# A change to a kernel

A Trainium2 kernel in raw Bass. Each change is traced through the code before it is run; then its result is given, and at the end why.

## The inputs

The reference program's inputs, by name, type and shape:

~~~text
x: float32 [4, 1024, 1024]
fside_BxSx1_0: float32 [4, 1024, 1]
cond_2048: float32 [4, 1024]
L0_ffn_G: float32 [1024, 8]
L0_ffn_gate_w: float32 [8, 128, 1024]
L0_ffn_up_w: float32 [8, 128, 1024]
L0_ffn_down_w: float32 [8, 1024, 128]
L0_ffn_lora_A: float32 [8, 16, 1024]
L0_ffn_lora_B: float32 [8, 1024, 16]
~~~

## The kernel

This version passes the check below. Parts that the changes do not touch are left out, as marked.

~~~python
from contextlib import ExitStack
import concourse.bass as bass
from concourse import mybir
ALU = mybir.AluOpType
ACT = mybir.ActivationFunctionType
AX = mybir.AxisListType
F32 = mybir.dt.float32
F16 = mybir.dt.float16
BF16 = mybir.dt.bfloat16
I32 = mybir.dt.int32
U32 = mybir.dt.uint32
U8 = mybir.dt.uint8
P = 128
QUAD = 32
K_TOP = 10240
DVE_COLS = 3072
GUESS = 7.17
SLOPE = 1.3 / 1.92
TINY_SQUARE = 2.0 ** -80
HALF_BIAS = float(127 * 2 ** 22 + 2 ** 22)
TWICE_BIAS = float(254 * 2 ** 23)
TO_WHOLE = 1.5 * 2.0 ** 23
RANGE = 2.0 ** 14
LIFT = 2.0 ** 4
LOWEST_BITS = -8388609
EXPONENT = 0x7F800000
SHIFT = 7
AIM = 28.0
BESIDE = 1.0 + 2.0 ** -21
def build(nc, x, side, cond, G, gate_w, up_w, down_w, lora_A, lora_B, out):
    B, S, H = x.shape
    E, F, _ = gate_w.shape
    R = lora_A.shape[1]
    C = S // P
    HT = H // P
    ROLES = 2
    Q = C * ROLES
    PARTS = 3
    VALS = 4
    NV = C * S
    ACT_COLS = NV - DVE_COLS
    COUNTS = 3
    DVE_CUTS = tuple(range(0, DVE_COLS + 1, S))
    ACT_CUTS = tuple(range(DVE_COLS, NV + 1, ACT_COLS // 4))
    DP, AP = len(DVE_CUTS) - 1, len(ACT_CUTS) - 1
    DVE_COUNTS = COUNTS * DP + 3
    ACT_COUNTS = COUNTS * AP
    SUMS = COUNTS + 3
    NEAR = 4
    BELOW_ORDER = (3, 0, 4, 1, 5, 2, 6, 7)
    OWN = DVE_COLS // S
    T = S * ROLES // P + E - 1
    N1 = 2 * F + R
    NG = F + R
    UP_AT, L_AT = F, 2 * F
    L_HI = F + R
    G_AT = L_HI + 2 * R
    NP = G_AT + F + R
    HALF = H // 2
    NX, NY = 3, 3
    PIECES, NC = 2 * C, 2
    assert F == P and E * R == P and E == 8 and C == 8 and B == 4
    SCALES_AT = {(0, 0): (1, 2), (0, 1): (3,), (1, 1): (4,), (1, 2): (5,), (2, 1): (6,), (2, 2): (7,)}
    SIDE_SUM_AT = (1, 3)
    DIAG_AT = 3
    AIM_AT = {(2, 2): 1, (5, 1): 2, (8, 0): 3, (10, 1): 4}
    DVE_COUNT_AT = {(3, 1): (1, 0), (3, 2): (1, 1), (4, 0): (1, 2), (5, 2): (2, 0), (6, 0): (2, 1),
                    (6, 1): (2, 2), (8, 0): (3, 0), (8, 1): (3, 1), (8, 2): (3, 2)}
    ACT_COUNT_AT = {(3, 1): (1, 0), (3, 2): (1, 1), (3, 3): (1, 2), (4, 1): (1, 3), (5, 3): (2, 0),
                    (6, 1): (2, 1), (6, 2): (2, 2), (6, 3): (2, 3), (8, 2): (3, 0), (8, 3): (3, 1),
                    (9, 1): (3, 2), (9, 2): (3, 3)}
    SUM_AT = {(5, 0): 1, (7, 2): 2, (10, 0): 3}
    BELOW_AT = {10: (0, 2), 11: (4,), 12: (6, 7)}
    DVE_BELOW_AT = {(10, 1): 1, (11, 1): 3, (12, 1): 5}
    BEST_AT = {(10, 2): 0, (11, 0): 1, (11, 2): 2, (12, 0): 3, (12, 2): 4, (13, 0): 5, (13, 1): 6, (13, 2): 7}
    NEAREST_AT, NEAREST_SPREAD_AT = (14, 1), (14, 3)
    RANK_AT = {(15, 0): (0, 1), (15, 1): (2, 3)}
    PICK_AT, PICK_SUM_AT = (15, 2), (16, 0)
    MASK_AT = {(16, 1): (0, 1), (16, 2): (2, 3), (17, 0): (4, 5), (17, 1): (6, 7)}
    MASK_SUM_AT = (18, 1)
    CHECK_AT = (18, 2)
    TURN_AT = {(18, 3): 0, (19, 0): 1, (19, 3): 2, (20, 0): 3, (20, 3): 4, (21, 0): 5, (21, 3): 6, (22, 0): 7}
    STORE_MT_AT = {(18, 3): 0, (19, 0): 1, (19, 3): 2, (20, 0): 3, (20, 3): 4, (21, 0): 5, (21, 3): 6, (22, 0): 7}
    MAX_AT = {(19, 2): 0, (20, 0): 1, (20, 1): 2, (20, 2): 3, (21, 0): 4, (21, 2): 5, (22, 0): 6, (22, 2): 7}
    PIECE_AT = {**{j + 1: j for j in range(9)}, **{j + 4: j for j in range(9, PIECES)}}
    PIECES_FIRST = 14
    with ExitStack() as ctx:
        def sb(name, shape, dt):
            return ctx.enter_context(nc.sbuf_tensor(name, shape, dt))
        def ps(name, shape, dt=F32):
            return ctx.enter_context(nc.psum_tensor(name, shape, dt))
        def sem(name):
            return ctx.enter_context(nc.semaphore(name))
# ... lines 94 to 105 left out
        y = sb("y", [P, NY, H], F32)
        piece = sb("piece", [P, NC, 3, HALF], F32)
        gr_parts = sb("gr_parts", [P, HT, PARTS, E], BF16)
        ident = sb("ident", [P, P], F16)
# ... lines 110 to 112 left out
        before = sb("before", [P, P], F16)
# ... lines 114 to 134 left out
        B_COLS = 3 * R
# ... lines 136 to 153 left out
        at += Q * T * VALS
        vals = mask[:, at:at + Q * VALS].rearrange("p (c r n) -> p c r n", c=C, r=ROLES)
        at += Q * VALS
        row_list = mask[:, at:at + Q * T].rearrange("p (q j) -> p q j", q=Q)
        at += Q * T
        chosen = mask[:, at:at + Q * E].rearrange("p (c r e) -> p c r e", c=C, r=ROLES)
        at += Q * E
        both = mask[:, at:at + (C + 1) * E].rearrange("p (c e) -> p c e", c=C + 1)
# ... lines 162 to 164 left out
        def temp(n, dt=F32):
            free[0] += 2 * n
            assert free[0] <= NV
            return mask[:, free[0] - 2 * n:free[0]].bitcast(dt)
# ... lines 169 to 171 left out
        place = by_c(temp(C * E))
        picked = temp(Q * E).rearrange("p (c r e) -> p c r e", c=C, r=ROLES)
        assert P == 1 << SHIFT
        slot, slot_whole, slot_tile, slot_in = temp(Q), temp(Q, I32), temp(Q, I32), temp(Q, I32)
# ... lines 176 to 182 left out
        def cell(n=1):
            cells[0] += n
            assert cells[0] <= 352
            return small[:, cells[0] - n:cells[0]]
# ... lines 187 to 205 left out
        def table_of(n, i, dt=F32):
            return where[:, n % 2, i, :].bitcast(dt)
# ... lines 208 to 211 left out
        expert = [table_of(n, 4, I32) for n in range(B)]
        pa = ps("pa", [P, 2, 512])
        pb = ps("pb", [P, 2, 512])
        pc = ps("pc", [P, 2, 512])
        pd = ps("pd", [P, 512])
        pm = ps("pm", [P, 512])
        whole = lambda b: b[:, :, :].rearrange("p a b -> p (a b)").rearrange("p (t k) -> p t k", t=HT)
        blocks = lambda b: b.bitcast(F16).rearrange("p (t k) -> p t k", t=HT)
        words = lambda b: blocks(b)[:, 0:HT // 2, :]
        blocks_of = lambda b: b[:, :, :].rearrange("p a b -> p (a b)").bitcast(F16).rearrange(
            "p (e j k) -> p e j k", e=2, j=HT)
        l1 = [pa[:, i, 0:N1] for i in range(2)]
        xt_ps = words(pb[:, 0, :])
        gt_ps = blocks(pb[:, 1, :])[:, 0:3, :]
        mt_ps = words(pd[:, :])
        spread_ps = pd[:, 0:NEAR * P]
        lora_ps = [blocks_of(b) for b in (pa, pb, pc, pa)]
        scores = pm[:, 0:C * PARTS * E].rearrange("p (c k e) -> p c e k", c=C, k=PARTS)
        ranks = pm[:, 192:192 + (C + 1) * E].rearrange("p (c e) -> p c e", c=C + 1)
        slots_ps = pm[:, 264:264 + T * VALS].rearrange("p (j n) -> p j n", j=T)
        rows_ps = pm[:, 360:360 + T]
        totals = pm[:, 384:384 + DP + AP]
        total = pm[:, 400:401]
        mask_rows = [nc.dram_tensor(f"mask_rows{i}", [S, H], U8, kind="Internal").ap() for i in range(2)]
        put_rows = [nc.dram_tensor(f"put_rows{i}", [ROLES * S, H], F32, kind="Internal").ap() for i in range(2)]
        x_landed = [sem(f"x_landed{c}") for c in range(C)]
        t_landed, side_landed, g_landed = sem("t_landed"), sem("side_landed"), sem("g_landed")
        w_landed = [sem(f"w_landed{e}") for e in range(E)]
        a_landed, b_landed = sem("a_landed"), sem("b_landed")
        consts_ready, g_cut = sem("consts_ready"), sem("g_cut")
        squared, norms_ready, norms_spread, scales_ready = (
            sem(n) for n in ("squared", "norms_ready", "norms_spread", "scales_ready"))
        b_high, b_cut = sem("b_high"), sem("b_cut")
        w_turned, hi_cut, lo_cut = sem("w_turned"), sem("hi_cut"), sem("lo_cut")
        a_turned, b_turned, a_high, a_low, b_stored = (
            sem(n) for n in ("a_turned", "b_turned", "a_high", "a_low", "b_stored"))
        lora_ready, b_again = sem("lora_ready"), sem("b_again")
        max_ready, exp_done, v_scaled, diag_done = (
            sem(n) for n in ("max_ready", "exp_done", "v_scaled", "diag_done"))
        threshold_ready, dve_counted, act_counted, summed = (
            sem(n) for n in ("threshold_ready", "dve_counted", "act_counted", "summed"))
        below_ready, best_taken, nearest_ready, nearest_spread = (
            sem(n) for n in ("below_ready", "best_taken", "nearest_ready", "nearest_spread"))
        mask_ready, mask_stored = sem("mask_ready"), sem("mask_stored")
        mask_turned, mt_ready, scores_ready = sem("mask_turned"), sem("mt_ready"), sem("scores_ready")
        logits_ready, probs_ready, chosen_ready, ranked, table_ready, slots_ready, routed, rows_listed, rows_placed = (
            sem(n) for n in ("logits_ready", "probs_ready", "chosen_ready", "ranked", "table_ready",
                             "slots_ready", "routed", "rows_listed", "rows_placed"))
        gathered = [sem(f"gathered{i}") for i in range(NX)]
        put = [sem(f"put{i}") for i in range(NY)]
        piece_landed = [sem(f"piece_landed{i}") for i in range(NC)]
        piece_stored = [sem(f"piece_stored{i}") for i in range(NC)]
        half_summed, summed_piece = sem("half_summed"), sem("summed_piece")
        last_x_landed = [sem(f"last_x_landed{c}") for c in range(C)]
        rows_landed = [sem(f"rows_landed{c}") for c in range(C)]
        last_summed, last_stored = sem("last_summed"), sem("last_stored")
        xt_turned, xt_ready, l1_done, silu_done = (
            sem(n) for n in ("xt_turned", "xt_ready", "l1_done", "silu_done"))
        g_ready, gt_turned, gt_ready, y_done, y_ready = (
            sem(n) for n in ("g_ready", "gt_turned", "gt_ready", "y_done", "y_ready"))
        x_rows = x.rearrange("b (p c) h -> b p c h", c=C)
        out_rows = out.rearrange("b (p c) h -> b p c h", c=C)
        put_roles = [a.rearrange("(r p c) h -> r p c h", r=ROLES, c=C) for a in put_rows]
        last_put = [[w1_raw[:, c, r * 2 * H:(r + 1) * 2 * H].bitcast(F32) for r in range(ROLES)]
                    for c in range(C)]
        side_rows = side.rearrange("b (p c) o -> b p (c o)", c=C)
        down_rows = down_w.rearrange("e (t p) f -> e p t f", p=P)
        lora_B_rows = lora_B.rearrange("e (p j) r -> p e (j r)", j=HT)
        lora_B_apart = lora_B.rearrange("e (j p) r -> e p j r", p=P)
        lora_A_rows = lora_A.rearrange("e r h -> (e r) h")
        def tile(n, i):
            return T * n + i
        block = ctx.enter_context(nc.Block())
        @block.sync
        def _(sp):
            def load_x(n):
                for c in range(C):
                    sp.dma_start(v[:, c, :], x_rows[n][:, c, :]).then_inc(x_landed[c], 16)
            def load_side(n):
                sp.dma_start(side_t, side_rows[n]).then_inc(side_landed, 16)
            def load_t(n):
                sp.dma_start(t_row[:, :], cond[n].partition_broadcast(P)).then_inc(t_landed, 16)
            load_side(0)
            load_t(0)
            load_x(0)
            sp.wait_ge(consts_ready, 1)
            sp.dma_start(g_raw.rearrange("p (t b) e -> p t (b e)", b=2),
                         G.rearrange("(t p b) e -> p t (b e)", p=P, b=2)).then_inc(g_landed, 16)
            sp.dma_start(raw_A, lora_A_rows).then_inc(a_landed, 16)
            sp.dma_start(flat_B.rearrange("p (e k) -> p e k", e=E), lora_B_rows).then_inc(b_landed, 16)
            for e in range(E):
                sp.dma_start(raw_gate[e], gate_w[e]).then_inc(w_landed[e], 16)
                sp.dma_start(raw_up[e], up_w[e]).then_inc(w_landed[e], 16)
                sp.dma_start(raw_down[e].rearrange("p (t f) -> p t f", t=HT),
                             down_rows[e]).then_inc(w_landed[e], 16)
            sp.wait_ge(squared, 2)
            for e in range(E):
                sp.dma_start(raw_B[:, e, :, :], lora_B_apart[e]).then_inc(b_again, 16)
            def wait_put(n):
                for i in range(NY):
                    sp.wait_ge(put[i], 16 * len(range(i, T * (n + 1), NY)))
            def load_piece(n, j):
                u = PIECES * n + j
                at, c, half = u % NC, j // 2, j % 2
                cols = slice(half * HALF, (half + 1) * HALF)
                if u >= NC:
                    sp.wait_ge(piece_stored[at], 16 * (u // NC))
                sp.dma_start(piece[:, at, 0, :], x_rows[n][:, c, cols]).then_inc(piece_landed[at], 16)
                for r in range(ROLES):
                    sp.dma_start(piece[:, at, 1 + r, :],
                                 put_roles[n % 2][r][:, c, cols]).then_inc(piece_landed[at], 16)
            def store_piece(n, j):
                u = PIECES * n + j
                c, half = j // 2, j % 2
                sp.wait_ge(summed_piece, u + 1)
                sp.dma_start(out_rows[n][:, c, half * HALF:(half + 1) * HALF],
                             piece[:, u % NC, 0, :]).then_inc(piece_stored[u % NC], 16)
            def move_mask(n):
                sp.wait_ge(mask_ready, n + 1)
                if n + 1 < B:
                    load_side(n + 1)
                    load_x(n + 1)
                else:
                    for c in range(C):
                        sp.dma_start(v[:, c, :], x_rows[n][:, c, :]).then_inc(last_x_landed[c], 16)
                if n >= 2:
                    sp.wait_ge(xt_turned, tile(n - 1, 0))
                sp.dma_start(mask_rows[n % 2].rearrange("(p c) h -> p (c h)", c=C),
                             mask_8).then_inc(mask_stored, 16)
            move_mask(0)
            sp.wait_ge(scores_ready, 1)
            load_t(1)
            for n in range(B):
                more = n + 1 < B
                if n == 0:
                    move_mask(1)
                else:
                    if n == 1:
                        sp.wait_ge(b_turned, 4)
                        sp.wait_ge(a_turned, 1)
                    wait_put(n - 1)
                    for j in range(PIECES + NC):
                        if j >= NC:
                            store_piece(n - 1, j - NC)
                        if j < PIECES:
                            load_piece(n - 1, j)
                        if more and j == PIECES_FIRST + NC - 1:
                            move_mask(n + 1)
                if n + 2 < B:
                    sp.wait_ge(scores_ready, n + 2)
                    load_t(n + 2)
            n = B - 1
            wait_put(n)
            for c in range(C):
                for r in range(ROLES):
                    sp.dma_start(last_put[c][r], put_roles[n % 2][r][:, c, :]).then_inc(rows_landed[c], 16)
            for c in range(C):
                sp.wait_ge(last_summed, c + 1)
                sp.dma_start(out_rows[n][:, c, :], v[:, c, :]).then_inc(last_stored, 16)
            sp.wait_ge(last_stored, 16 * C)
            for i in range(NC):
                sp.wait_ge(piece_stored[i], 16 * len(range(i, PIECES * (B - 1), NC)))
        @block.gpsimd
        def _(pool):
            nc.gpsimd.memset(one[:, :], 1.0)
            nc.gpsimd.memset(one16[:, :], 1.0)
            nc.gpsimd.memset(ident[:, :], 0.0)
            nc.gpsimd.memset(ident32, 0.0)
            nc.gpsimd.memset(before[:, :], 1.0)
            nc.gpsimd.memset(half_less[:, :], -0.5)
            nc.gpsimd.memset(s_act[:, :, :], 1.0)
            nc.gpsimd.iota(expert_no.bitcast(I32), pattern=[[1, E]], base=0, channel_multiplier=0)
            nc.gpsimd.iota(tile_no.bitcast(I32), pattern=[[1, T]], base=0, channel_multiplier=0)
            nc.gpsimd.iota(token_less.bitcast(I32), pattern=[[1, C], [S, ROLES]], base=-ROLES * S, channel_multiplier=C)
            nc.gpsimd.iota(slot_int.bitcast(I32), pattern=[[1, P]], base=0, channel_multiplier=0)
            pool.drain()
            for eye in (ident[:, :], ident32):
                nc.gpsimd.affine_select(out=eye, in_=eye, compare_op=ALU.not_equal, fill=1.0, base=0,
                                        pattern=[[-1, P]], channel_multiplier=1)
            nc.gpsimd.affine_select(out=before[:, :], in_=before[:, :], compare_op=ALU.is_gt, fill=0.0,
                                    base=0, pattern=[[1, P]], channel_multiplier=-1)
            for ints in (expert_no, tile_no, token_less):
                nc.gpsimd.tensor_copy(ints, ints.bitcast(I32))
            nc.gpsimd.tensor_copy(slot_no[:, :], slot_int.bitcast(I32))
            pool.drain()
            pool.sem_inc(consts_ready, 1)
            nc.gpsimd.memset(lb[:, :, :], 0.0)
            nc.gpsimd.memset(xg[:, :, :].rearrange("p i h -> p (i h)").bitcast(F16), 0.0)
            nc.gpsimd.memset(parts_B, 0.0)
            pool.drain()
            lowest_reg = pool.alloc_register("lowest")
            pool.reg_mov(lowest_reg, LOWEST_BITS)
            lowest = pool.snap(lowest_reg)
            def diagonal(n):
                pool.wait_ge(v_scaled, C * (n + 1))
                own = bass.AP(v, 0, [[C * S, P], [S + 1, C], [C, P]])
                nc.gpsimd.affine_select(out=own, in_=own, compare_op=ALU.not_equal, fill=lowest,
                                        base=0, pattern=[[0, C], [-1, P]],
                                        channel_multiplier=1).then_inc(diag_done, 1)
            def below_third(n, q):
                c = BELOW_ORDER[q]
                if q == 0:
                    pool.wait_ge(summed, SUMS * n + COUNTS + 1)
                elif q == 4:
                    pool.wait_ge(below_ready, (C - OWN) * n + 2)
                else:
                    pool.wait_ge(best_taken, C * n + {2: 1, 6: 3, 7: 5}[q])
                nc.gpsimd.tensor_tensor(below[q], v[:, c, :], mask[:, c * S:(c + 1) * S],
                                        ALU.mult).then_inc(below_ready, 1)
            diagonal(0)
            pool.wait_ge(g_landed, 16)
            rest_of = g_raw
            for k in range(PARTS):
                nc.gpsimd.tensor_copy(gr_parts[:, :, k, :], rest_of)
# ... lines 426 to 442 left out
            def gather(n, i):
                g = tile(n, i)
                if g >= NX:
                    pool.wait_ge(xt_turned, g - NX + 1)
                pool.indirect_dma_start(
                    out=xg[:, g % NX, :], out_offset=None, in_=mask_rows[n % 2],
                    in_offset=bass.IndirectOffsetOnAxis(ap=mask_row[n][:, i:i + 1], axis=0),
                    bounds_check=S - 1, oob_is_err=False).then_inc(gathered[g % NX], 16)
            def put_out(n, i):
                g = tile(n, i)
                pool.wait_ge(y_ready, 2 * (g + 1))
                pool.indirect_dma_start(
                    out=put_rows[n % 2], out_offset=bass.IndirectOffsetOnAxis(ap=put_row[n][:, i:i + 1], axis=0),
                    in_=y[:, g % NY, :], in_offset=None,
                    bounds_check=ROLES * S - 1, oob_is_err=False).then_inc(put[g % NY], 16)
            def sum_piece(n, j):
                u = PIECES * n + j
                at = u % NC
                pool.wait_ge(piece_landed[at], 48 * (u // NC + 1))
                nc.gpsimd.tensor_tensor(piece[:, at, 0, :], piece[:, at, 0, :], piece[:, at, 1, :],
                                        ALU.add).then_inc(half_summed, 1)
                pool.wait_ge(half_summed, u + 1)
                nc.gpsimd.tensor_tensor(piece[:, at, 0, :], piece[:, at, 0, :], piece[:, at, 2, :],
                                        ALU.add).then_inc(summed_piece, 1)
# ... lines 467 to 488 left out
        def _(pe):
            pe.wait_ge(consts_ready, 1)
            def sum_one(n, k, at):
                pe.wait_ge(dve_counted, DVE_COUNTS * n + at)
                pe.matmul(total, ones, one_cnt, start=True, stop=True).then_inc(summed, 1)
            def sum_side(n):
                sum_one(n, 0, 1)
            def sum_count(n, k):
                pe.wait_ge(dve_counted, DVE_COUNTS * n + 1 + DP * k)
                pe.matmul(totals[:, 0:DP], ones, dve_cnt, start=True, stop=True)
                pe.wait_ge(act_counted, ACT_COUNTS * n + AP * k)
                pe.matmul(totals[:, DP:DP + AP], minus_half, act_cnt, start=True, stop=True).then_inc(summed, 1)
            def sum_pick(n):
                sum_one(n, COUNTS + 1, 1 + DP * COUNTS + 1)
            def sum_mask(n):
                sum_one(n, COUNTS + 2, 1 + DP * COUNTS + 2)
            def spread_nearest(n):
                pe.wait_ge(nearest_ready, n + 1)
                pe.matmul(spread_ps, ones, diagonals.rearrange("p j n -> p (j n)"),
                          start=True, stop=True).then_inc(nearest_spread, 1)
            def spread_norms():
                pe.wait_ge(norms_ready, 1)
                pe.matmul(pd[:, 0:2 * P], ones, norm_rows.rearrange("p k n -> p (k n)"),
                          start=True, stop=True).then_inc(norms_spread, 1)
            def turn_expert(e):
                pe.wait_ge(w_landed[e], 48)
                for i, (raw, bank) in enumerate(((raw_gate[e], pa), (raw_up[e], pb), (raw_down[e], pc))):
                    if e > 0:
                        pe.wait_ge(lo_cut, 3 * (e - 1) + i + 1)
                    for t in range(HT):
                        rows = own_rows(raw, t) if i < 2 else raw[:, t * P:(t + 1) * P]
                        last = pe.transpose(whole(bank)[:, t, :], rows, ident32)
                    last.then_inc(w_turned, 1)
            def turn_lora():
                pe.wait_ge(lo_cut, 3 * E - 2)
                pe.wait_ge(a_landed, 16)
                for t in range(HT):
                    last = pe.transpose(whole(pa)[:, t, :], own_rows(raw_A, t), ident32)
                last.then_inc(a_turned, 1)
                pe.wait_ge(b_cut, 1)
                for k in range(E // 2):
# ... lines 530 to 536 left out
                    for q in range(2 * HT):
                        at = (2 * HT * k + q) * B_COLS
                        last = pe.transpose(bank[:, q // HT, q % HT, :], parts_B[:, at:at + P], ident[:, :])
                    last.then_inc(b_turned, 1)
            def turn_mask(n, c):
                pe.wait_ge(mask_ready, n + 1)
                if n > 0 or c > 0:
                    pe.wait_ge(mt_ready, C * n + c)
                turned = words_of(mask_8[:, c * S:(c + 1) * S])
                for t in range(HT // 2):
                    last = pe.transpose(mt_ps[:, t, :], turned[:, t, :], ident[:, :])
                last.then_inc(mask_turned, 1)
            def score(n, c):
                pe.wait_ge(mt_ready, C * n + c + 1)
                for t in range(HT):
                    last = pe.matmul(pm[:, c * PARTS * E:(c + 1) * PARTS * E], mt[:, c % 2, t, :],
                                     gr_parts[:, t, :, :].rearrange("p k e -> p (k e)"),
                                     start=(t == 0), stop=(t == HT - 1))
                if c == C - 1:
                    last.then_inc(scores_ready, 1)
            def rank(n):
                pe.wait_ge(chosen_ready, n + 1)
                flat = both.rearrange("p c e -> p (c e)")
                pe.matmul(ranks.rearrange("p c e -> p (c e)"), before[:, :], flat, start=True, stop=False)
                for c in range(C):
                    last = pe.matmul(ranks[:, c + 1:C + 1, :], ones16,
                                     both[:, c:c + 1, :].to_broadcast([P, C - c, E]),
                                     start=False, stop=(c == C - 1))
                last.then_inc(ranked, 1)
            def place_rows(n):
                pe.wait_ge(rows_listed, n + 1)
                for q in range(Q):
                    last = pe.matmul(rows_ps, eq_slot[:, q, :], row_list[:, q, :],
                                     start=(q == 0), stop=(q == Q - 1))
                last.then_inc(rows_placed, 1)
            def place_slots(n):
                pe.wait_ge(table_ready, n + 1)
                for q in range(Q):
                    last = pe.matmul(slots_ps.rearrange("p j n -> p (j n)"), eq_slot[:, q, :],
                                     table[:, q, :, :].rearrange("p j n -> p (j n)"),
                                     start=(q == 0), stop=(q == Q - 1))
                last.then_inc(slots_ready, 1)
            def turn_x(n, i):
                g = tile(n, i)
                pe.wait_ge(gathered[g % NX], 16 * (g // NX + 1))
                if g > 0:
                    pe.wait_ge(xt_ready, g)
                turned = words_of(xg[:, g % NX, :])
                for t in range(HT // 2):
                    last = pe.transpose(xt_ps[:, t, :], turned[:, t, :], ident[:, :])
                last.then_inc(xt_turned, 1)
            def load_expert(n, i):
                return pe.value_load(expert[n][0:1, i:i + 1], min_val=0, max_val=E - 1)
            def first_layer(n, i, e):
                g = tile(n, i)
                pe.wait_ge(xt_ready, g + 1)
                if g >= 2:
                    pe.wait_ge(g_ready, g - 1)
                for t in range(HT):
                    for k in range(2):
                        last = pe.matmul(l1[g % 2], xt[:, g % 2, t, :],
                                         w1[:, bass.ds(e, 1), t, k, :].rearrange("p o n -> p (o n)"),
                                         start=(t == 0 and k == 0), stop=(t == HT - 1 and k == 1))
                last.then_inc(l1_done, 1)
            def turn_g(n, i):
                g = tile(n, i)
                pe.wait_ge(g_ready, g + 1)
                if g > 0:
                    pe.wait_ge(gt_ready, g)
                for k, at in enumerate((G_AT, 0, F)):
                    last = pe.transpose(gt_ps[:, k, :], g_parts[:, g % 2, at:at + P], ident[:, :])
                last.then_inc(gt_turned, 1)
            def second_layer(n, i, e):
                g = tile(n, i)
                pe.wait_ge(gt_ready, g + 1)
                for half in range(2):
                    cols = slice(half * HALF, (half + 1) * HALF)
                    if g > 0:
                        pe.wait_ge(y_ready, 2 * (g - 1) + half + 1)
                    high, low, lora = (gt[:, g % 2, k, :] for k in range(3))
                    own = lambda w: w.rearrange("p o h -> p (o h)")
                    pe.matmul(pc[:, half, :], high, own(wd[:, bass.ds(e, 1), 0, cols]), start=True, stop=False)
                    pe.matmul(pc[:, half, :], high, own(wd[:, bass.ds(e, 1), 1, cols]), start=False, stop=False)
                    pe.matmul(pc[:, half, :], low, own(wd[:, bass.ds(e, 1), 0, cols]), start=False, stop=False)
                    pe.matmul(pc[:, half, :], lora, own(lb[:, bass.ds(e, 1), cols]),
                              start=False, stop=True).then_inc(y_done, 1)
            turn_expert(0)
# ... lines 624 to 691 left out
        @block.scalar
        def _(act):
            def exponential(n, c):
                act.wait_ge(max_ready, C * n + c + 1)
                nc.scalar.activation(v[:, c, :], v[:, c, :], ACT.Exp, bias=neg_max[:, c:c + 1],
                                     accum_out=row_sum[:, c:c + 1]).then_inc(exp_done, 1)
            def count(n, k, p):
                if p == 0:
                    if k == 1:
                        act.wait_ge(diag_done, n + 1)
                    act.wait_ge(threshold_ready, COUNTS * n + k)
                cols = slice(ACT_CUTS[p], ACT_CUTS[p + 1])
                nc.scalar.activation(mask[:, cols], v_flat[:, cols], ACT.Sign, bias=t_at[k - 1], scale=-1.0,
                                     accum_out=act_cnt[:, p:p + 1]).then_inc(act_counted, 1)
            def square(landed, amount, raw, k, done):
                act.wait_ge(landed, amount)
                if done:
                    act.wait_ge(squared, done)
                nc.scalar.activation(unused, raw, ACT.Square,
                                     accum_out=squares[:, k:k + 1]).then_inc(squared, 1)
            def cut_high(e):
                act.wait_ge(w_turned, 3 * e + 2)
                nc.scalar.activation(w1[:, e, :, 0, 0:F], whole(pa), ACT.Copy, scale=s1).then_inc(hi_cut, 1)
                nc.scalar.activation(w1[:, e, :, 0, UP_AT:UP_AT + F], whole(pb), ACT.Copy,
                                     scale=s1).then_inc(hi_cut, 1)
                act.wait_ge(w_turned, 3 * e + 3)
                nc.scalar.activation(wd[:, e, 0, :], whole(pc).rearrange("p t k -> p (t k)"), ACT.Copy,
                                     scale=s2).then_inc(hi_cut, 1)
            def cut_lora_high():
                act.wait_ge(a_turned, 1)
                nc.scalar.activation(xt[:, 0, :, :], whole(pa), ACT.Copy, scale=s1)
                nc.scalar.activation(w1[:, :, :, 0, L_AT:L_AT + R],
                                     whole(pa).rearrange("p t (e r) -> p e t r", e=E), ACT.Copy,
                                     scale=s1).then_inc(a_high, 1)
            def store_lora(k):
                act.wait_ge(b_turned, k + 1)
                nc.scalar.activation(
                    lb[0:B_COLS, 2 * k:2 * k + 2, :].rearrange("p e (j k) -> p e j k", j=HT),
                    lora_ps[(k + 1) % 3][0:B_COLS, :, :, :], ACT.Copy).then_inc(b_stored, 1)
            def store_mt(n, c):
                act.wait_ge(mask_turned, C * n + c + 1)
                nc.scalar.activation(parts_in(mt[:, c % 2, :, :]), bytes_of(mt_ps), ACT.Copy).then_inc(mt_ready, 1)
            def store_xt(n, i):
                g = tile(n, i)
                act.wait_ge(xt_turned, g + 1)
                if g >= 2:
                    act.wait_ge(l1_done, g - 1)
                nc.scalar.activation(parts_in(xt[:, g % 2, :, :]), bytes_of(xt_ps), ACT.Copy).then_inc(xt_ready, 1)
            def silu(n, i):
                g = tile(n, i)
                act.wait_ge(l1_done, g + 1)
                nc.scalar.activation(s_act[:, g % 2, 0:F], l1[g % 2][:, 0:F], ACT.Silu,
                                     scale=d1).then_inc(silu_done, 1)
            def store_y(n, i, half):
                g = tile(n, i)
                act.wait_ge(y_done, 2 * g + half + 1)
                if g >= NY and half == 0:
                    act.wait_ge(put[g % NY], 16 * (g // NY))
                nc.scalar.activation(y[:, g % NY, half * HALF:(half + 1) * HALF], pc[:, half, :], ACT.Copy,
                                     scale=y_scale[n][:, i:i + 1]).then_inc(y_ready, 1)
            def square_expert(e):
                square(w_landed[e], 48, raw_gate[e], 2 * e, 3 * e + 2)
                square(w_landed[e], 48, raw_up[e], 2 * e + 1, 3 * e + 3)
                square(w_landed[e], 48, raw_down[e], 2 * E + 1 + e, 3 * e + 4)
            def counts(n, k):
                for p in range(AP):
                    count(n, k, p)
# ... lines 759 to 765 left out
            counts(0, 2)
            counts(0, 3)
            for e in range(2, E):
                square_expert(e)
            act.wait_ge(scales_ready, 1)
            cut_high(0)
            act.wait_ge(b_again, 16 * E)
            nc.scalar.activation(parts_of_B[:, :, 0:R], flat_B.rearrange("p (g r) -> p g r", r=R),
                                 ACT.Copy, scale=s2).then_inc(b_high, 1)
            store_mt(0, 0)
            for c in range(1, C):
                store_mt(0, c)
                cut_high(c)
            cut_lora_high()
            def probabilities(n):
                act.wait_ge(logits_ready, n + 1)
                nc.scalar.activation(prob, logits, ACT.Exp).then_inc(probs_ready, 1)
            store_lora(0)
            probabilities(0)
            for k in range(1, E // 2):
                store_lora(k)
            for c in range(C):
                exponential(1, c)
            for n in range(B):
                more = n + 1 < B
                def between(i, spot):
                    if more and (i, spot) in ACT_COUNT_AT:
                        k, p = ACT_COUNT_AT[i, spot]
                        count(n + 1, k, p)
                    if more and (i, spot) in STORE_MT_AT:
                        store_mt(n + 1, STORE_MT_AT[i, spot])
                store_xt(n, 0)
                store_xt(n, 1)
                for i in range(T):
                    silu(n, i)
                    between(i, 0)
                    if i + 2 < T:
                        store_xt(n, i + 2)
                    between(i, 1)
                    if i >= 2:
                        store_y(n, i - 2, 0)
                    between(i, 2)
                    if i >= 2:
                        store_y(n, i - 2, 1)
                    between(i, 3)
                store_y(n, T - 2, 0)
                store_y(n, T - 2, 1)
                if more:
                    probabilities(n + 1)
                store_y(n, T - 1, 0)
                store_y(n, T - 1, 1)
                if n + 2 < B:
                    for c in range(C):
                        exponential(n + 2, c)
        @block.vector
        def _(dve):
            V = nc.vector
            def maximum(n, c):
                dve.wait_ge(x_landed[c], 16 * (n + 1))
                V.tensor_reduce(neg_max[:, c:c + 1], v[:, c, :], AX.X, ALU.max,
                                negate=True).then_inc(max_ready, 1)
            def side_sum(n):
                dve.wait_ge(side_landed, 16 * (n + 1))
                dve.wait_ge(t_landed, 16 * (n + 1))
                V.tensor_reduce(one_cnt, side_t, AX.X, ALU.add,
                                apply_absolute_value=True).then_inc(dve_counted, 1)
                V.tensor_reduce(t_sum, t_row[:, :], AX.X, ALU.add, apply_absolute_value=True)
            def scale_rows(n, c):
                half = C // 2
                if c % half == 0:
                    dve.wait_ge(exp_done, C * n + c + half)
                    cut = slice(c, c + half)
                    V.reciprocal(coef[:, cut], row_sum[:, cut])
                    dve.drain()
                    V.scalar_tensor_tensor(coef[:, cut], coef[:, cut], 1.0 / float(S) ** 0.5,
                                           side_t[:, cut], ALU.mult, ALU.mult)
                    dve.drain()
                V.scalar_tensor_tensor(v[:, c, :], v[:, c, :], coef[:, c:c + 1], t_row[:, :],
                                       ALU.mult, ALU.mult).then_inc(v_scaled, 1)
            LACK = P * ACT_COLS / 2 - float(K_TOP)
            def aim(n, k):
                dve.wait_ge(summed, SUMS * n + k)
                if k == 1:
                    V.scalar_tensor_tensor(t_at[0], total, GUESS / (float(S) ** 3.5), t_sum,
                                           ALU.mult, ALU.mult)
                    dve.drain()
                    dve.sem_inc(threshold_ready, 1)
                    return
                V.tensor_reduce(raw_miss, totals, AX.X, ALU.add)
                dve.drain()
                if k == 2:
                    V.tensor_scalar(miss_1, raw_miss, LACK, None, ALU.add)
                    V.tensor_scalar(gap, raw_miss, LACK, SLOPE / K_TOP, ALU.add, ALU.mult)
                    V.tensor_scalar(push, raw_miss, -LACK, 0.002, ALU.is_ge, ALU.mult)
                    dve.drain()
                    V.tensor_scalar(gap, gap, -0.4, 1.0, ALU.max, ALU.min)
                    dve.drain()
                    V.scalar_tensor_tensor(gap, gap, 0.999, push, ALU.add, ALU.add)
                    dve.drain()
                    V.tensor_tensor(t_at[1], gap, t_at[0], ALU.mult)
                elif k == 3:
                    V.tensor_scalar(miss_2, raw_miss, LACK, None, ALU.add)
                    V.tensor_scalar(miss_aim, raw_miss, LACK + AIM, None, ALU.add)
                    V.tensor_tensor(t_step, t_at[1], t_at[0], ALU.subtract)
                    dve.drain()
                    V.tensor_tensor(miss_step, miss_1, miss_2, ALU.subtract)
                    V.tensor_tensor(reach, t_step, miss_aim, ALU.mult)
                    dve.drain()
                    V.scalar_tensor_tensor(miss_step, miss_step, 0.0, miss_step, ALU.is_equal, ALU.add)
# ... lines 875 to 884 left out
            def count(n, k, p):
                if k == 1 and p == 0:
                    dve.wait_ge(diag_done, n + 1)
                cols = slice(DVE_CUTS[p], DVE_CUTS[p + 1])
                V.tensor_scalar(mask[:, cols], v_flat[:, cols], t_at[k - 1], None, ALU.is_ge, ALU.add,
                                accum_out=dve_cnt[:, p:p + 1]).then_inc(dve_counted, 1)
            def below_third(n, q):
                c = BELOW_ORDER[q]
                if q == 1:
                    dve.wait_ge(summed, SUMS * n + COUNTS + 1)
                else:
                    dve.wait_ge(best_taken, C * n + q - 1)
                V.scalar_tensor_tensor(below[q], v[:, c, :], t_at[COUNTS - 1], v[:, c, :],
                                       ALU.is_lt, ALU.mult)
                dve.drain()
            def take_best(n, q):
                if BELOW_ORDER[q] >= OWN:
                    dve.wait_ge(below_ready, (C - OWN) * n + sum(c >= OWN for c in BELOW_ORDER[:q + 1]))
                V.max(best[:, 8 * q:8 * (q + 1)], below[q]).then_inc(best_taken, 1)
            def nearest_below(n):
                dve.drain()
                V.max(nearest, best)
                dve.drain()
                V.tensor_tensor(diagonals, ident[:, :].unsqueeze(1).to_broadcast([P, NEAR, P]),
                                nearest[:, 0:NEAR].unsqueeze(2).to_broadcast([P, NEAR, P]),
                                ALU.mult).then_inc(nearest_ready, 1)
                V.tensor_scalar(beside, nearest[:, 0:NEAR], BESIDE, None, ALU.mult)
            def rank_nearest(n, places_of):
                if places_of[0] == 0:
                    dve.wait_ge(nearest_spread, n + 1)
                    dve.drain()
                for j in places_of:
                    V.tensor_scalar(unread[j], spread_ps, beside[:, j:j + 1], None, ALU.is_ge, ALU.add,
                                    accum_out=places[:, j:j + 1])
            def pick(n):
                dve.drain()
                V.tensor_scalar(picked_at, places, short_1, None, ALU.is_equal)
                dve.drain()
                V.scalar_tensor_tensor(picked_at, places, short, picked_at, ALU.is_equal, ALU.add)
                dve.drain()
                V.tensor_tensor(picked_at, picked_at, nearest[:, 0:NEAR], ALU.mult)
                dve.drain()
                V.tensor_reduce(one_cnt, picked_at, AX.X, ALU.add).then_inc(dve_counted, 1)
            def make_mask(n, chunks):
                if chunks[0] == 0:
                    dve.wait_ge(summed, SUMS * n + COUNTS + 2)
                    V.tensor_scalar(now, total, 0.5, None, ALU.mult)
                    dve.drain()
                for c in chunks:
                    V.tensor_scalar(mask_8[:, c * S:(c + 1) * S], v[:, c, :], now, None,
                                    ALU.is_ge, ALU.add, accum_out=row_count[:, c:c + 1])
                if chunks[-1] == C - 1:
                    dve.drain()
                    V.tensor_reduce(one_cnt, row_count, AX.X, ALU.add).then_inc(dve_counted, 1)
            def spread(cnt, tab):
                for q in range(P // QUAD):
                    own = slice(QUAD * q, QUAD * (q + 1))
                    V.tensor_copy(tab[0:QUAD, P + QUAD * q:P + QUAD * (q + 1)],
                                  cnt[own, :].to_broadcast([QUAD, QUAD]))
                dve.drain()
                V.transpose(tab[0:QUAD, 0:P], tab[0:QUAD, P:2 * P])
                dve.drain()
                for q in range(1, P // QUAD):
                    V.tensor_copy(tab[QUAD * q:QUAD * (q + 1), 0:P], tab[0:QUAD, 0:P])
                dve.drain()
# ... lines 950 to 1025 left out
            def check_mask(n):
                dve.wait_ge(summed, SUMS * n + COUNTS + 3)
                V.tensor_scalar(miss_all, total, -float(K_TOP), None, ALU.add)
                dve.drain()
                missed = dve.value_load(miss_all[0:1, :].bitcast(I32))
                with dve.If(missed != 0):
                    general_mask(n)
                dve.drain()
                dve.sem_inc(mask_ready, 1)
            def cut_low(e):
                for i, (bank, high, low) in enumerate((
                        (pa, w1[:, e, :, 0, 0:F], w1[:, e, :, 1, 0:F]),
                        (pb, w1[:, e, :, 0, UP_AT:UP_AT + F], w1[:, e, :, 1, UP_AT:UP_AT + F]),
                        (pc, wd[:, e, 0, :].rearrange("p (t k) -> p t k", t=HT),
                         wd[:, e, 1, :].rearrange("p (t k) -> p t k", t=HT)))):
                    dve.wait_ge(hi_cut, 3 * e + i + 1)
                    V.scalar_tensor_tensor(low, whole(bank), s2 if i == 2 else s1, high, ALU.mult,
                                           ALU.subtract).then_inc(lo_cut, 1)
            def cut_lora_low():
                dve.wait_ge(a_high, 1)
                V.scalar_tensor_tensor(xt[:, 1, :, :], whole(pa), s1, xt[:, 0, :, :], ALU.mult,
                                       ALU.subtract).then_inc(a_low, 1)
                dve.drain()
                V.tensor_copy(w1[:, :, :, 1, L_AT:L_AT + R],
                              xt[:, 1, :, :].rearrange("p t (e r) -> p e t r", e=E)).then_inc(lora_ready, 1)
            def largest_norms():
                dve.wait_ge(squared, 3 * E + 2)
                V.tensor_reduce(norms[:, 0:1], squares[:, 0:2 * E + 1], AX.X, ALU.max)
                V.tensor_reduce(norms[:, 1:2], squares[:, 2 * E + 1:3 * E + 2], AX.X, ALU.max)
                dve.drain()
                V.tensor_tensor(norm_rows, ident[:, :].unsqueeze(1).to_broadcast([P, 2, P]),
                                norms.unsqueeze(2).to_broadcast([P, 2, P]), ALU.mult).then_inc(norms_ready, 1)
# ... lines 1058 to 1082 left out
            def choose(n):
# ... lines 1084 to 1095 left out
                number = expert_no.unsqueeze(1).to_broadcast([P, C, E])
                for r in range(ROLES):
                    V.tensor_tensor(chosen[:, :, r, :], number,
                                    top_at[:, :, r:r + 1].to_broadcast([P, C, E]), ALU.is_equal)
# ... lines 1100 to 1103 left out
            def powers(n):
                V.tensor_scalar(power, row_count, 1.0, None, ALU.max)
                dve.drain()
                V.tensor_scalar(power.bitcast(I32), power.bitcast(I32), EXPONENT, None, ALU.bitwise_and)
                dve.drain()
                V.tensor_scalar(power, power, 2.0, None, ALU.mult)
# ... lines 1110 to 1124 left out
            def split_weights(n):
                pair = w_pair.rearrange("p (c r) -> p c r", c=C)
                for k in range(PARTS):
                    V.tensor_copy(vals[:, :, :, k], pair)
                    if k < PARTS - 1:
                        dve.drain()
                        V.tensor_tensor(pair, pair, vals[:, :, :, k], ALU.subtract)
                        dve.drain()
                V.tensor_copy(vals[:, :, :, PARTS], power.unsqueeze(2).to_broadcast([P, C, ROLES]))
                dve.drain()
            def place_pairs(n):
# ... lines 1136 to 1148 left out
                dve.drain()
                V.tensor_tensor(picked, chosen, place.unsqueeze(2).to_broadcast([P, C, ROLES, E]), ALU.mult)
                dve.drain()
                V.tensor_reduce(slot.rearrange("p (c r) -> p c r", c=C), picked, AX.X, ALU.add)
# ... lines 1153 to 1165 left out
            def find_experts(n):
                V.tensor_tensor(tile_past, tile_no.unsqueeze(2).to_broadcast([P, T, E]),
                                tiles_to.unsqueeze(1).to_broadcast([P, T, E]), ALU.is_ge)
                dve.drain()
                V.tensor_reduce(expert_f, tile_past, AX.X, ALU.add)
                dve.drain()
                V.tensor_scalar(expert[n], expert_f, float(E - 1), None, ALU.min)
            def take_rows(n):
                dve.wait_ge(rows_placed, n + 1)
                V.tensor_scalar(no_first, rows_ps, float(-S), float(-S), ALU.is_ge, ALU.mult)
                dve.drain()
                V.scalar_tensor_tensor(mask_row[n], rows_ps, float(ROLES * S), no_first, ALU.add, ALU.add)
                dve.drain()
                dve.sem_inc(routed, 1)
                V.tensor_scalar(put_row[n], rows_ps, float(ROLES * S), None, ALU.add)
            def fill_table(n):
                V.tensor_tensor(table, eq_tile.unsqueeze(3).to_broadcast([P, Q, T, VALS]),
                                vals.rearrange("p c r n -> p (c r) n").unsqueeze(2).to_broadcast(
                                    [P, Q, T, VALS]), ALU.mult).then_inc(table_ready, 1)
            def take_slots(n):
                dve.wait_ge(slots_ready, n + 1)
                V.tensor_reduce(y_scale[n], slots_ps[:, :, 0:PARTS], AX.X, ALU.add)
                V.tensor_scalar(g_scale[n], slots_ps[:, :, PARTS], one_scale, None, ALU.mult)
                dve.drain()
                V.tensor_scalar(y_scale[n], y_scale[n], y_unscale, None, ALU.mult)
                dve.drain()
# ... lines 1192 to 1206 left out
            def store_gt(n, i):
                g = tile(n, i)
                dve.wait_ge(gt_turned, g + 1)
                if g >= 2:
                    dve.wait_ge(y_done, 2 * (g - 1))
                V.tensor_copy(gt[:, g % 2, :, :], gt_ps).then_inc(gt_ready, 1)
            def route(n):
                choose(n)
                powers(n)
                place_pairs(n)
                find_experts(n)
                weigh(n)
                take_rows(n)
                split_weights(n)
                fill_table(n)
                if n > 0 and n + 1 < B:
                    side_sum(n + 1)
                    scale_rows(n + 1, 0)
                take_slots(n)
# ... lines 1226 to 1246 left out
            largest_norms()
            make_mask(0, range(0, 4))
            make_scales()
            make_mask(0, range(4, C))
            check_mask(0)
            for e in range(E):
                cut_low(e)
                maximum(1, e)
            cut_lora_low()
            route(0)
            for n in range(B):
                more = n + 1 < B
                def between(i, spot):
                    here = (i, spot)
                    if not more:
                        return
                    if here == (0, 0) and n == 0:
                        side_sum(n + 1)
                        scale_rows(n + 1, 0)
                    for c in SCALES_AT.get(here, ()):
                        scale_rows(n + 1, c)
                    if here in AIM_AT:
                        aim(n + 1, AIM_AT[here])
                    if here in DVE_COUNT_AT:
                        k, p = DVE_COUNT_AT[here]
                        count(n + 1, k, p)
                    if here in DVE_BELOW_AT:
                        below_third(n + 1, DVE_BELOW_AT[here])
                    if here in BEST_AT:
                        take_best(n + 1, BEST_AT[here])
                    if here == NEAREST_AT:
                        nearest_below(n + 1)
                    if here in RANK_AT:
                        rank_nearest(n + 1, RANK_AT[here])
                    if here == PICK_AT:
                        pick(n + 1)
                    if here in MASK_AT:
                        make_mask(n + 1, MASK_AT[here])
                    if here == CHECK_AT:
                        check_mask(n + 1)
                    if n + 2 < B and here in MAX_AT:
                        maximum(n + 2, MAX_AT[here])
                for i in range(T):
                    between(i, 0)
                    gate(n, i)
                    between(i, 1)
                    if i >= 1:
                        store_gt(n, i - 1)
                    between(i, 2)
                store_gt(n, T - 1)
                if more:
                    route(n + 1)
            for c in range(C):
                dve.wait_ge(last_x_landed[c], 16)
                dve.wait_ge(rows_landed[c], 32)
                for r in range(ROLES):
                    last = V.tensor_tensor(v[:, c, :], v[:, c, :], last_put[c][r], ALU.add)
                    if r + 1 < ROLES:
                        dve.drain()
                last.then_inc(last_summed, 1)
_INS = ['x', 'fside_BxSx1_0', 'cond_2048', 'L0_ffn_G', 'L0_ffn_gate_w', 'L0_ffn_up_w',
        'L0_ffn_down_w', 'L0_ffn_lora_A', 'L0_ffn_lora_B']
_OUTS = [((4, 1024, 1024), 'float32')]
def kernel(**inputs):
    import numpy as _np
    import concourse.bacc as _bacc
    from concourse import mybir as _mybir
    from concourse.bass_utils import run_bass_kernel_spmd as _run
    nc = _bacc.Bacc("TRN2", target_bir_lowering=False, num_devices=1)
    arrays, args = {}, []
    for name in _INS:
        a = _np.ascontiguousarray(inputs[name])
        arrays[f"in_{name}_dram"] = a
        args.append(nc.dram_tensor(f"in_{name}_dram", a.shape, _mybir.dt.from_np(a.dtype),
                                   kind="ExternalInput").ap())
    for i, (shape, dtype) in enumerate(_OUTS):
        dt = _mybir.dt.from_np(_np.dtype(dtype))
        args.append(nc.dram_tensor(f"out_{i}_dram", shape, dt, kind="ExternalOutput").ap())
    build(nc, *args)
    r = _run(nc, [arrays], core_ids=[0])
    return r.results[0]["out_0_dram"]
~~~

## The check

Each version is built for the chip and then run in the instruction-level simulator with its race detector on. The run must end, and the outputs must be finite and agree with the reference within bounds. A version can fail by a data race, a semaphore race, a deadlock, NaN or inf, wrong values, a read of memory that it has not written, or a refusal by the build. The simulator fills memory that was never written with NaN and refuses most reads of bytes that still belong to an earlier tile. The race detector takes semaphore waits and drains, with what follows from them, as order. Queue order serves between TensorE's matmuls and transposes, except in the row-tile case below; on another engine it does not order a compute instruction's write after an earlier compute instruction's read, whatever the distance. It also counts as data races, when nothing orders them, two engines on one PSUM bank and 32-partition quadrant, reads included; two matmuls from different row tiles of one tiling mode into one bank and quadrant; and two Pool instructions in which different Q7 cores both read or both write the same 16 partitions, the cores being counted from each operand's start partition. A wait on an engine's compute instruction covers its earlier compute instructions. Most reads of SBUF or PSUM bytes last written under another tensor's name are refused, padding included.

## Change 1, to the kernel above

~~~diff
--- before.py
+++ after.py
@@ -263,7 +263,7 @@
         piece_stored = [sem(f"piece_stored{i}") for i in range(NC)]
         half_summed, summed_piece = sem("half_summed"), sem("summed_piece")
         last_x_landed = [sem(f"last_x_landed{c}") for c in range(C)]
-        rows_landed = [sem(f"rows_landed{c}") for c in range(C)]
+        rows_landed = [sem(f"rows_landed{k}") for k in range(2 * C)]
         last_summed, last_stored = sem("last_summed"), sem("last_stored")
         xt_turned, xt_ready, l1_done, silu_done = (
             sem(n) for n in ("xt_turned", "xt_ready", "l1_done", "silu_done"))
@@ -363,12 +363,12 @@
             n = B - 1
             wait_put(n)
             for c in range(C):
-                for r in range(ROLES):
-                    sp.dma_start(last_put[c][r], put_roles[n % 2][r][:, c, :]).then_inc(rows_landed[c], 16)
-            for c in range(C):
-                sp.wait_ge(last_summed, c + 1)
-                sp.dma_start(out_rows[n][:, c, :], v[:, c, :]).then_inc(last_stored, 16)
-            sp.wait_ge(last_stored, 16 * C)
+                for h in range(2):
+                    cols = slice(h * HALF, (h + 1) * HALF)
+                    for r in range(ROLES):
+                        sp.dma_start(last_put[c][r][:, cols],
+                                     put_roles[n % 2][r][:, c, cols]).then_inc(rows_landed[2 * c + h], 16)
+            sp.wait_ge(last_stored, 32 * C)
             for i in range(NC):
                 sp.wait_ge(piece_stored[i], 16 * len(range(i, PIECES * (B - 1), NC)))
         @block.gpsimd
@@ -817,6 +817,11 @@
                 if n + 2 < B:
                     for c in range(C):
                         exponential(n + 2, c)
+            for c in range(C):
+                for h in range(2):
+                    cols = slice(h * HALF, (h + 1) * HALF)
+                    act.wait_ge(last_summed, 2 * c + h + 1)
+                    act.dma_start(out_rows[B - 1][:, c, cols], v[:, c, cols]).then_inc(last_stored, 16)
         @block.vector
         def _(dve):
             V = nc.vector
@@ -1298,12 +1303,14 @@
                     route(n + 1)
             for c in range(C):
                 dve.wait_ge(last_x_landed[c], 16)
-                dve.wait_ge(rows_landed[c], 32)
-                for r in range(ROLES):
-                    last = V.tensor_tensor(v[:, c, :], v[:, c, :], last_put[c][r], ALU.add)
-                    if r + 1 < ROLES:
-                        dve.drain()
-                last.then_inc(last_summed, 1)
+                for h in range(2):
+                    cols = slice(h * HALF, (h + 1) * HALF)
+                    dve.wait_ge(rows_landed[2 * c + h], 32)
+                    for r in range(ROLES):
+                        last = V.tensor_tensor(v[:, c, cols], v[:, c, cols], last_put[c][r][:, cols], ALU.add)
+                        if r + 1 < ROLES:
+                            dve.drain()
+                    last.then_inc(last_summed, 1)
 _INS = ['x', 'fside_BxSx1_0', 'cond_2048', 'L0_ffn_G', 'L0_ffn_gate_w', 'L0_ffn_up_w',
         'L0_ffn_down_w', 'L0_ffn_lora_A', 'L0_ffn_lora_B']
 _OUTS = [((4, 1024, 1024), 'float32')]
~~~

### Trace

1. The diff, hunk by hunk.
 - Hunk 1: `rows_landed` grows from C = 8 semaphores to 2 * C = 16.
 - Hunk 2 (sync): each load of `last_put[c][r]` is cut into two column halves of HALF = 512 fp32, counted on `rows_landed[2 * c + h]`. The output stores leave this queue, and with them `sp.wait_ge(last_summed, c + 1)`. The closing wait becomes `last_stored >= 32 * C`.
 - Hunk 3 (scalar): after the loop over n, 16 stores of half rows of `v` to `out_rows[B - 1]`, each behind a wait on `last_summed`.
 - Hunk 4 (vector): the final additions run per half, with 16 increments of `last_summed`.

2. Semaphore count. The printed names come to about 112 after the change: 32 up to the weight-cut group, 65 through the routing group, 85 with gathered, put, piece and last_x, 16 for `rows_landed`, and 11 after that. The Trainium skill gives 256 per NeuronCore. A few may sit in left-out lines, but growth is only 8. The new names `rows_landed0` to `rows_landed15` repeat no printed name. No space problem follows.

3. Shapes of the loads. `last_put[c][r]` is `w1_raw[:, c, r * 2 * H:(r + 1) * 2 * H].bitcast(F32)`; an H-wide fp32 row results if the raw elements have two bytes, which the former load into it from a [P, H] source confirms. `[:, cols]` with h = 0 takes 0:512, and with h = 1 takes 512:1024. The source `put_roles[1][r][:, c, cols]` is [128, 512] fp32. Both sides match, and rows are contiguous runs of 2 KiB. Partition is dim 0, stepping one row. The access is legal for a DMA issued from SP.

4. Do the split loads still cover what is read? The loop gives c = 0: indices 0, 1; c = 3: 6, 7; c = 7: 14, 15. Each index receives two DMAs (r = 0, 1) of 16, total 32. The vector engine waits `rows_landed[2 * c + h]` at 32, the sum of everything that ever increments that semaphore, so no partial fill can meet it. It then reads `last_put[c][r][:, cols]` with the same `cols`, under the same tensor `w1_raw`. All bytes read are written and landed.

5. Could the loads overwrite weights still in use by TensorE? The loads stand behind `wait_put(n)` with n = 3, which waits for every put of all B * T tiles. A put waits `y_ready` at 2 * (g + 1); `store_y` waits `y_done`, incremented by second-layer matmuls, which on the in-order matmul stream follow the first-layer matmuls of the same tile. The last put thus covers the last read of `w1`. `wait_put` also orders the read of `put_rows[1]` after all writes of it. Splitting the columns changes none of this order.

6. Vector additions. For c = 0, h = 0: wait `last_x_landed[0]` at 16, wait `rows_landed[0]` at 32, add role 0 in place on `v[:, 0, 0:512]`, drain, add role 1 and increment `last_summed` to 1. For h = 1 the columns are 512:1024, so the missing drain between the role-1 add of h = 0 and the role-0 add of h = 1 joins two disjoint ranges, both in `v` and in `w1_raw`. The only read-after-write in a half has its `dve.drain()` because r + 1 < ROLES for r = 0. For c = 7 the last increment brings 16. Both inputs are SBUF tensors spanning from partition 0, so they start in the same quadrant.

7. Is `last_x_landed[c]` still enough for both halves? It counts one DMA of the whole row `v[:, c, :]`, and the wait precedes the h loop. That DMA follows `mask_ready` at B, so earlier readers of `v` in the printed mask code are finished. The wait is closed for both halves.

8. Stores from the scalar queue. For c = 0, h = 0 the wait is 1; for c = 3, h = 1 it is 8; for c = 7, h = 1 it is 16. Producer order on the vector engine is c outer, h inner, index 2 * c + h, the same numbering. `last_summed` has increments from one engine only, each attached to the role-1 add, so value 2 * c + h + 1 means that half's final add has completed, and the role-0 add before it is drained. Does the store race with the vector engine working on the other half? The DMA reads `v[:, c, cols]` only, while later adds write other columns. No later write returns to the stored half. Legality: the Trainium skill says a plain copy issued from ACT is HWDGE, alongside SP, so the new issuing engine is allowed; source is SBUF, destination DRAM.

9. Does the store collide with other writes to `out`? The piece stores write `out_rows[n - 1]` for n = 1 to 3, batches 0 to 2. The new stores write batch 3, each half once. They read no DRAM. Disjoint.

10. Closing wait. 8 * 2 stores at 16 give 256 = 32 * 8. Only these DMAs increment `last_stored`, and SP waits for the full sum, so it ends only after all outputs landed. Are completions out of FIFO a problem? The full sum needs each one. The `piece_stored` waits that follow are unchanged.

11. Deadlock question. SP issues all 32 loads without waiting for anything downstream, then waits `last_stored`. The vector loop needs SP's loads and the earlier `last_x` loads in `move_mask(3)`. ACT reaches its tail after `store_y(3, T - 1, 1)`, which needs nothing of the tail; `y_ready` from it lets the puts run, which let `wait_put(3)` pass. The chain is ACT stores y, Pool puts, SP loads, DVE adds, ACT stores, SP ends. ACT's first tail wait comes after its last contribution to that chain, so there is no cycle. Removing `sp.wait_ge(last_summed, c + 1)` removes an order that only served the moved store.

12. Names and indentation: the tail sits at the level of `for n in range(B)` in the scalar function, uses `B - 1` and its own `cols`; `HALF` belongs to `build`. Values are the same sums in the same order. Lines left out of `gate` and `general_mask` do not bear on the tail.

13. Weighing: no fault was found. The riskiest new access is the ACT-queue read of `v[:, c, cols]` while the vector engine adds on; `act.wait_ge(last_summed, 2 * c + h + 1)` closes it, with the column split keeping other adds away. The forecast is that the version passes.

Verdict before the run: it passes the check (chance of passing: 94 in 100).

### Result

The version passed the check. It also gave the right result on a Trainium2 chip.

## Why change 1 passed

A near version failed with a semaphore race:

~~~text
SemaphoreRace: DVE (I-23217) waits for semaphore $185 rows_landed0 >= 32, which can be met by SP (I-450) (incremented it to 16), SP (I-451) (incremented it to 32) and also by SP (I-452) (incremented it to 48), SP (I-453) (incremented it to 64): on hardware the wait may pass after either.
~~~

From that version to this one:

~~~diff
--- before.py
+++ after.py
@@ -264,5 +264,5 @@
         half_summed, summed_piece = sem("half_summed"), sem("summed_piece")
         last_x_landed = [sem(f"last_x_landed{c}") for c in range(C)]
-        rows_landed = [sem(f"rows_landed{c}") for c in range(C)]
+        rows_landed = [sem(f"rows_landed{k}") for k in range(2 * C)]
         last_summed, last_stored = sem("last_summed"), sem("last_stored")
         xt_turned, xt_ready, l1_done, silu_done = (
@@ -368,5 +368,5 @@
                     for r in range(ROLES):
                         sp.dma_start(last_put[c][r][:, cols],
-                                     put_roles[n % 2][r][:, c, cols]).then_inc(rows_landed[c], 16)
+                                     put_roles[n % 2][r][:, c, cols]).then_inc(rows_landed[2 * c + h], 16)
             sp.wait_ge(last_stored, 32 * C)
             for i in range(NC):
@@ -1306,5 +1306,5 @@
                 for h in range(2):
                     cols = slice(h * HALF, (h + 1) * HALF)
-                    dve.wait_ge(rows_landed[c], 32 * (h + 1))
+                    dve.wait_ge(rows_landed[2 * c + h], 32)
                     for r in range(ROLES):
                         last = V.tensor_tensor(v[:, c, cols], v[:, c, cols], last_put[c][r][:, cols], ALU.add)
~~~

The place most easily broken is the pairing of half-row loads with the vector engine's waits. SP now issues four DMAs per `c`, two per half, with no wait between them. The vector engine adds half 0 while half 1's loads may still be in flight. What keeps this right is one semaphore per half: `.then_inc(rows_landed[2 * c + h], 16)` and `dve.wait_ge(rows_landed[2 * c + h], 32)`. Each semaphore gets exactly two increments of 16, so 32 is its full sum and means both role loads of that half have landed.

The near version kept one semaphore per `c`, raised by four DMAs to 64, and waited `32 * (h + 1)`. Its message names the first wait: `rows_landed0 >= 32` can be met by I-450 and I-451, but also by I-452 and I-453. The deciding rule comes from the message and from the Trainium skill's DMA page: DMAs in flight on one semaphore complete per engine, so early completions of a later DMA can fill an earlier count. On the chip the add could therefore read half 0 before it landed; that failure on a chip is not run. The near version's second wait, at 64, was the full sum and safe.

The trace in hindsight. The forecast was right, and step 4 decided it: "the sum of everything that ever increments that semaphore, so no partial fill can meet it" is the property whose absence the near version's message reports. Step 10 applies the same test to `last_stored`: 16 stores of 16 give 256, the whole sum. Step 8 covers `last_summed`, raised by vector instructions alone.

Step 2's total of about 112 semaphores leaves room for unseen names, and step 3 infers a two-byte raw element, as the allocation of `w1_raw` is left out; the pass, in the checker and on the chip, settles both doubts.

To carry over. When a DMA is split into pieces that a consumer takes one at a time, check that each wait asks for the full sum of all increments its semaphore can have in flight, that every increment it does not count is ordered after the wait or after the increments it counts, or that each piece has its own semaphore.
